# A change to a kernel

A Trainium2 kernel in raw Bass. Each change is traced through the code before it is run; then its result is given, and at the end why.

## The inputs

From the reference program:

~~~python
kernel_name = 'mk_flamingo_gated_d2_seqx_r8_5a418d'
~~~

The reference program's inputs, by name, type and shape:

~~~text
x: float32 [64, 64, 128]
ctx_1024: float32 [64, 64, 128]
mask_BxSxS2_ik1: int32 [64, 64, 64]
g_xattn: float32 [2]
g_ffn: float32 [2]
L0_xattn_w_q: float32 [128, 128]
L0_xattn_b_q: float32 [128]
L0_xattn_w_k: float32 [128, 128]
L0_xattn_b_k: float32 [128]
L0_xattn_w_v: float32 [128, 128]
L0_xattn_b_v: float32 [128]
L0_xattn_w_o: float32 [128, 128]
L0_xattn_b_o: float32 [128]
L0_ffn_Wg: float32 [8, 128]
L0_ffn_W1: float32 [8, 128, 512]
L0_ffn_b1: float32 [8, 512]
L0_ffn_W2: float32 [8, 512, 128]
L0_ffn_b2: float32 [8, 128]
L1_xattn_in_proj_weight: float32 [128, 384]
L1_xattn_in_proj_bias: float32 [384]
L1_xattn_out_proj_weight: float32 [128, 128]
L1_xattn_out_proj_bias: float32 [128]
L1_ffn_w_router: float32 [128, 16]
L1_ffn_w_fc: float32 [16, 128, 64]
L1_ffn_w_gate: float32 [16, 128, 64]
L1_ffn_w_proj: float32 [16, 64, 128]
~~~

## The kernel

This version passes the check below. Parts that the changes do not touch are left out, as marked.

~~~python
from contextlib import ExitStack
import concourse.bass as bass
from concourse import mybir
F32 = mybir.dt.float32
BF16 = mybir.dt.bfloat16
I32 = mybir.dt.int32
U32 = mybir.dt.uint32
ALU = mybir.AluOpType
ACT = mybir.ActivationFunctionType
X = mybir.AxisListType.X
B, S, D = 64, 64, 128
H, DK = 16, 8
HP = H // 2
VW = 2 + 2 * DK
P = 128
NT = B * S // P
E0, HID0 = 8, 512
NC0 = HID0 // P
REGION = B * S + P
MAX_TILES = NT + E0 - 1
ROWS = E0 * REGION + (MAX_TILES - NT) * P
E1, HID1 = 16, 64
CAP = 2 * S // E1
SLOTS = E1 * CAP
EPS = 1e-5
SCALE = DK ** -0.5
# ... lines 27 to 33 left out
def pipeline(eng, steps, count):
    most = max(skew for _, skew in steps)
    least = min(0, min(skew for _, skew in steps))
    first = most + 2 + most % 2
    last = count + least
    last -= (last - first) % 2
    def alone(n):
        for step, skew in steps:
# ... lines 42 to 45 left out
    with eng.Fori(0, (last - first) // 2) as i:
        for u in range(2):
            for step, skew in steps:
# ... lines 49 to 52 left out
def wait(eng, sem, value):
    if not (isinstance(value, int) and value <= 0):
        eng.wait_ge(sem, value)
# ... lines 56 to 59 left out
        self.eng, self.sem, self.base, self.n, self.k = eng, sem, t * n, n, 0
    def __call__(self, ins, alone=False):
        self.k += 1
        assert self.k <= self.n
        ins.then_inc(self.sem, 1)
        self.eng.wait_ge(self.sem, self.base + self.k)
        if alone:
            apart(self.eng)
Q = 4
NQ = NT // Q
def run(steps):
    first = min(skew for _, _, skew in steps)
    last = max(skew for _, _, skew in steps)
    for n in range(first, NT + last):
        for step, every, skew in steps:
            if (n - skew) % every == 0 and 0 <= n - skew < NT:
                step((n - skew) // every)
def attention(nc, layer, x_all, w, dram, r, hook):
    with ExitStack() as ctx:
        def sb(name, shape, dt=F32):
            return ctx.enter_context(nc.sbuf_tensor(f"{name}_{layer}", shape, dt))
        def ps(name, shape, dt=F32):
            return ctx.enter_context(nc.psum_tensor(f"{name}_{layer}", shape, dt))
        def sem(name):
            return ctx.enter_context(nc.semaphore(f"{name}_{layer}"))
        masked = layer == 0
        E = E0 if masked else E1
        RING = 16
        ctx_in = sb("ctx_in", [P, 2, Q, D])
        mask_in = sb("mask_in", [P, 2, Q, S], I32)
        mask_zero = sb("mask_zero", [P, Q, S])
        mask_all = sb("mask_all", [P, Q])
        mask_value = sb("mask_value", [P, Q])
        mask_bias = sb("mask_bias", [P, 2, Q, S], BF16)
        stats = sb("stats", [P, 6])
        mv = sb("mv", [P, 2, Q, 2])
        rstd = sb("rstd", [P, 2, Q])
        shift = sb("shift", [P, 2, Q])
        xn = sb("xn", [P, Q, D])
        xnT = sb("xnT", [P, Q, P])
# ... lines 100 to 106 stand in the diff
        rden = sb("rden", [P, 2 * HP, 2])
        av = sb("av", [P, Q, D])
        avT = sb("avT", [P, Q, P])
        maxes = sb("maxes", [P, 2, H])
        r_stats = sb("r_stats", [P, 6])
        r_mv = sb("r_mv", [P, 2, Q, 2])
        r_rstd = sb("r_rstd", [P, 2, Q])
        r_shift = sb("r_shift", [P, 2, Q])
        r_xn = sb("r_xn", [P, RING, D]) if masked else r["xn"]
        r_xnT = sb("r_xnT", [P, Q, P])
        S_ps = [ps("S_ps0", [P, HP, S]), ps("S_ps1", [P, HP, S])]
# ... lines 118 to 123 left out
        V_ps = Q_ps[:, :, :].rearrange("p u (b j d) -> p u b j d", b=2, j=HP)
        A_ps = ps("A_ps", [P, 512])
        AV = A_ps[:, 0:2 * HP * VW].rearrange("p (m c) -> p m c", c=VW)
# ... lines 127 to 135 left out
        ln_ready = sem("ln_ready")
        xn_ready = sem("xn_ready")
        bo_added = sem("bo_added")
        x_turned = sem("x_turned")
        xnT_ready = sem("xnT_ready")
        ctx_turned = sem("ctx_turned")
        ctxT_ready = sem("ctxT_ready")
        q_made = sem("q_made")
        qT_ready = sem("qT_ready")
        k_made = sem("k_made")
        kT_ready = sem("kT_ready")
# ... lines 147 to 153 stand in the diff
        probs_turned = sem("probs_turned")
        probT_ready = sem("probT_ready")
        av_made = sem("av_made")
        rden_ready = sem("rden_ready")
        divided = sem("divided")
        av_turned = sem("av_turned")
        avT_ready = sem("avT_ready")
        y_made = sem("y_made")
        y_added = sem("y_added")
        r_bn_done = sem("r_bn_done")
        r_stats_ready = sem("r_stats_ready")
# ... lines 165 to 171 left out
        if masked:
# ... lines 173 to 178 left out
            picked = sb("r_picked", [P, Q, E])
            row = sb("r_row", [P, RING], I32)
            choose_chain = sem("choose_chain")
            chosen_ready = sem("chosen_ready")
            ranked = sem("ranked")
            rows_chain = sem("rows_chain")
            counted = sem("counted")
            rows_ready = sem("rows_ready")
            scattered = [sem(f"scattered{k}") for k in range(4)]
        else:
            fetched = [sem(f"fetched{k}") for k in range(4)]
# ... lines 190 to 196 stand in the diff
                    sp.dma_start(x_all[:, q * Q * D:(q + 1) * Q * D].rearrange("p (u d) -> p u d", u=Q),
                                 dram["x"][rows, :].rearrange("(u p) d -> p u d", p=P)).then_inc(x_in[q % 2], 16)
                wait(sp, ctx_turned, q - 1)
                sp.dma_start(ctx_in[:, q % 2, :, :], dram["ctx"][rows, :].rearrange("(u p) d -> p u d", p=P)).then_inc(ctx_loaded[q % 2], 16)
                if masked:
                    wait(sp, mask_made, q - 1)
                    sp.dma_start(mask_in[:, q % 2, :, :], dram["mask"][rows, :].rearrange("(u p) k -> p u k", p=P)).then_inc(mask_loaded[q % 2], 16)
# ... lines 204 to 209 stand in the diff
                if t >= 4:
                    pool.wait_ge(fetched[t % 4], 16 * (t // 4))
                pool.indirect_dma_start(x_all[:, t * D:(t + 1) * D], None, r["expert_out"],
# ... lines 213 to 218 stand in the diff
                    half = slice(s * S, (s + 1) * S)
                    nc.gpsimd.memset(v_blk[half, :, :, :, :, s:s + 1], 1.0).then_inc(zeroed, 1)
                pool.wait_ge(zeroed, 3)
            def norm(q):
                pool.wait_ge(ln_stats, Q * (q + 1))
                wait(pool, xn_ready, Q * (q - 1))
                nc.gpsimd.tensor_tensor(mv[:, q % 2, :, 1], mv[:, q % 2, :, 1], w["eps"][:, :], ALU.add).then_inc(ln_rstd, 1)
                pool.wait_ge(ln_rstd, 3 * q + 1)
                nc.gpsimd.tensor_scalar(mv[:, q % 2, :, 0], mv[:, q % 2, :, 0], -1.0, None, ALU.mult).then_inc(ln_rstd, 1)
                nc.gpsimd.tensor_tensor(rstd[:, q % 2, :], mv[:, q % 2, :, 1], w["minus_half"][:, :], ALU.pow).then_inc(ln_rstd, 1)
                pool.wait_ge(ln_rstd, 3 * q + 3)
                nc.gpsimd.tensor_tensor(shift[:, q % 2, :], mv[:, q % 2, :, 0], rstd[:, q % 2, :], ALU.mult).then_inc(ln_ready, 1)
            def add_bias(q):
# ... lines 232 to 247 stand in the diff
                nc.gpsimd.tensor_tensor(r_mv[:, q % 2, :, 1], r_mv[:, q % 2, :, 1], w["eps"][:, :], ALU.add).then_inc(r_rstd_ready, 1)
                pool.wait_ge(r_rstd_ready, 3 * q + 1)
                nc.gpsimd.tensor_scalar(r_mv[:, q % 2, :, 0], r_mv[:, q % 2, :, 0], -1.0, None, ALU.mult).then_inc(r_rstd_ready, 1)
                nc.gpsimd.tensor_tensor(r_rstd[:, q % 2, :], r_mv[:, q % 2, :, 1], w["minus_half"][:, :], ALU.pow).then_inc(r_rstd_ready, 1)
                pool.wait_ge(r_rstd_ready, 3 * q + 3)
                nc.gpsimd.tensor_tensor(r_shift[:, q % 2, :], r_mv[:, q % 2, :, 0], r_rstd[:, q % 2, :], ALU.mult).then_inc(r_ready, 1)
            def scatter(t):
                pool.wait_ge(rows_ready, t // Q + 1)
                if t >= 4:
# ... lines 257 to 263 stand in the diff
                for s in scattered:
                    pool.wait_ge(s, 16 * NT // 4)
            else:
                for t in range(Q):
                    fetch(t)
                clear()
                for t in range(Q, 2 * Q):
                    fetch(t)
                run(steps + [(lambda t: fetch(t + 2 * Q) if t + 2 * Q < NT else None, 1, -8)])
        @block.scalar
        def _(act):
            def normed(t):
# ... lines 276 to 278 left out
                nc.scalar.activation(xn[:, u, :], x_all[:, t * D:(t + 1) * D], ACT.Identity, bias=shift[:, q % 2, u:u + 1],
                                     scale=rstd[:, q % 2, u:u + 1]).then_inc(xn_ready, 1)
            def xnT_out(q):
                act.wait_ge(x_turned, q + 1)
                wait(act, q_made, q)
                nc.scalar.copy(xnT[:, :, :], X_ps[:, :, :]).then_inc(xnT_ready, 1)
            def ctxT_out(q):
                act.wait_ge(ctx_turned, q + 1)
                wait(act, v_made, 2 * (q - 1))
                nc.scalar.copy(ctxT[:, q % 2, :, :], X_ps[:, :, :]).then_inc(ctxT_ready, 1)
            def q_out(q):
                act.wait_ge(q_made, q + 1)
                wait(act, scored, Q * (q - 1))
# ... lines 292 to 298 stand in the diff
                    act.wait_ge(v_made, 2 * q + h + 1)
                    act.wait_ge(zeroed, 3)
                    wait(act, av_made, Q * (q - 2) + 2 * h + 2)
                    for s in range(2):
                        half = slice(s * S, (s + 1) * S)
                        last = nc.scalar.copy(v_blk[half, q % 2, 2 * h:2 * h + 2, :, :, 2 + s * DK:2 + (s + 1) * DK].rearrange("p u b j d -> p (u b j) d"),
                                              V_ps[half, 2 * h:2 * h + 2, :, :, :].rearrange("p u b j d -> p (u b j) d"))
                    last.then_inc(v_ready, 1)
                return step
            def exp(g):
                def step(t):
# ... lines 310 to 317 left out
            def r_normed(t):
                q, u = t // Q, t % Q
                act.wait_ge(r_ready, q + 1)
                if masked and t >= RING:
                    act.wait_ge(scattered[t % 4], 16 * ((t - RING) // 4 + 1))
                to = r_xn[:, t % RING, :] if masked else r_xn[:, t * D:(t + 1) * D]
                nc.scalar.activation(to, x_all[:, t * D:(t + 1) * D], ACT.Identity, bias=r_shift[:, q % 2, u:u + 1],
# ... lines 325 to 332 left out
            steps = [(xnT_out, Q, -4), (r_xnT_out, Q, 17), (ctxT_out, Q, -5), (avT_out, Q, 6), (v_out(0), Q, -1), (v_out(1), Q, 0)]
            if not masked:
                steps += [(keep_logits, Q, 18)]
            run(steps + [(exp(0), 1, 0), (q_out, Q, -4), (k_out, Q, -3), (normed, 1, -8), (r_normed, 1, 12)] + hook["act"] + [(exp(1), 1, 0)])
        @block.vector
        def _(dve):
            def maximum(g):
                def step(t):
                    heads = slice(g * HP, (g + 1) * HP)
                    dve.wait_ge(scored, t + 1)
                    nc.vector.tensor_reduce(maxes[:, t % 2, heads], S_ps[g][:, :, :], X, ALU.max).then_inc(max_ready, 1)
                return step
            def subtract(g):
                def step(t):
                    heads = slice(g * HP, (g + 1) * HP)
                    dve.wait_ge(max_ready, 2 * t + g + 1)
                    wait(dve, probs_turned, 2 * (t - 2) + g + 1)
                    nc.vector.tensor_tensor(
                        prob[:, t % 2, heads, :], S_ps[g][:, :, :],
                        maxes[:, t % 2, heads].unsqueeze(2).to_broadcast([P, HP, S]), ALU.subtract).then_inc(shifted, 1)
                return step
            def divide(p):
# ... lines 355 to 359 left out
                nc.vector.tensor_tensor(av[:, 2 * h:2 * h + 2, :].rearrange("p u (j r d) -> p (u j) r d", j=HP, r=2),
                                        AV[:, :, 2:].rearrange("p m (r d) -> p m r d", r=2),
                                        rden[:, :, :].unsqueeze(3).to_broadcast([P, 2 * HP, 2, DK]),
                                        ALU.mult).then_inc(divided, 1)
            def add(q):
                xq = x_all[:, q * Q * D:(q + 1) * Q * D].rearrange("p (u d) -> p u d", u=Q)
# ... lines 366 to 368 left out
            def stat(t):
                if masked:
# ... lines 371 to 374 left out
                nc.vector.bn_stats(stats[:, :], x_all[:, t * D:(t + 1) * D]).then_inc(bn_done, 1)
# ... lines 376 to 379 left out
            def r_stat(t):
                dve.wait_ge(y_added, t // Q + 1)
                wait(dve, r_stats_ready, t)
                nc.vector.bn_stats(r_stats[:, :], x_all[:, t * D:(t + 1) * D]).then_inc(r_bn_done, 1)
# ... lines 384 to 387 left out
            def mask(q):
# ... lines 389 to 392 left out
                step(nc.vector.tensor_scalar(mask_value[:, :], mask_all[:, :], ALL_MASKED, MASKED, ALU.mult, ALU.add))
                wait(dve, scored, Q * (q - 1))
                nc.vector.tensor_tensor(mask_bias[:, q % 2, :, :], mask_zero[:, :, :],
                                        mask_value[:, :].unsqueeze(2).to_broadcast([P, Q, S]), ALU.mult).then_inc(mask_made, 1)
            def choose(q):
# ... lines 398 to 401 left out
                step(nc.vector.tensor_tensor(same[:, :, :], LOG, most[:, :].unsqueeze(2).to_broadcast(each), ALU.is_equal))
                step(nc.vector.tensor_tensor(level[:, :, :], same[:, :, :],
                                             r["from_last"][:, E1 - E:E1].unsqueeze(1).to_broadcast(each), ALU.mult))
                step(nc.vector.tensor_reduce(first[:, :], level[:, :, :], X, ALU.max))
                wait(dve, ranked, q)
                nc.vector.tensor_tensor(chosen[:, :, :], level[:, :, :], first[:, :].unsqueeze(2).to_broadcast(each),
                                        ALU.is_equal).then_inc(chosen_ready, 1)
            def rows(q):
# ... lines 410 to 412 left out
                step(nc.vector.tensor_tensor(place[:, :, :], RANK[:, 0:Q, :], r["start"][:, :].unsqueeze(1).to_broadcast([P, Q, E]), ALU.add))
                nc.vector.tensor_tensor(r["start"][:, :], r["start"][:, :], RANK[:, Q, :], ALU.add).then_inc(counted, 1)
                step(nc.vector.tensor_tensor(picked[:, :, :], place[:, :, :], chosen[:, :, :], ALU.mult))
# ... lines 416 to 420 left out
            steps = [(maximum(0), 1, 0), (subtract(0), 1, 0), (maximum(1), 1, 0), (subtract(1), 1, 0),
                     (divide, 2, 3), (add, Q, 6), (stat, 1, -12), (r_stat, 1, 8), (aggregate, 1, -12), (r_aggregate, 1, 8)]
            if masked:
                steps += [(choose, Q, 18), (rows, Q, 19), (mask, Q, -4)]
            run(steps)
        @block.tensor
        def _(pe):
            ident = w["ident"]
            def turn_x(q):
                pe.wait_ge(xn_ready, Q * (q + 1))
                pe.wait_ge(ctxT_ready, q + 1)
                if masked:
# ... lines 433 to 436 left out
            def turn_ctx(q):
                pe.wait_ge(ctx_loaded[q % 2], 16 * (q // 2 + 1))
                wait(pe, xnT_ready, q)
                wait(pe, chosen_ready if masked else logits_read, q - 5)
# ... lines 441 to 443 left out
            def turn_r(q):
                pe.wait_ge(r_xn_ready, Q * (q + 1))
                pe.wait_ge(xnT_ready, min(q + 6, NQ))
                if masked:
                    wait(pe, counted, q)
                for u in range(Q):
                    t = q * Q + u
                    from_ = r_xn[:, t % RING, :] if masked else r_xn[:, t * D:(t + 1) * D]
# ... lines 452 to 458 left out
            def rank(q):
                pe.wait_ge(chosen_ready, q + 1)
                pe.wait_ge(ctxT_ready, min(q + 7, NQ))
                nc.tensor.matmul(RANK[:, 0:Q, :], r["before"][:, :], chosen[:, :, :], start=True, stop=False, skip_group_check=True)
                for u in range(Q):
                    last = nc.tensor.matmul(RANK[:, u + 1:Q + 1, :], r["ones"][:, :],
                                            chosen[:, u:u + 1, :].to_broadcast([P, Q - u, E]), start=False, stop=u == Q - 1,
# ... lines 466 to 475 left out
            def project_v(h):
                def step(q):
                    pe.wait_ge(kT_ready, q + 1)
                    wait(pe, v_ready, 2 * q + h)
                    wv = w["wv"][:, :].rearrange("p (j r d) -> p j r d", j=HP, r=2)
                    for u in (2 * h, 2 * h + 1):
                        for b in range(2):
                            for s in range(2):
                                last = nc.tensor.matmul(V_ps[s * S:(s + 1) * S, u, b, :, :], ctxT[:, q % 2, u, b * S:(b + 1) * S],
                                                        wv[:, :, s, :], start=True, stop=True, skip_group_check=True)
                    last.then_inc(v_made, 1)
                return step
# ... lines 488 to 494 stand in the diff
                    for g in range(2):
                        nc.tensor.matmul(S_ps[g][:, :, :], w["ident_bf"][:, :],
                                         mask_bias[:, q % 2, u, :].unsqueeze(1).to_broadcast([P, HP, S]),
                                         start=True, stop=False, skip_group_check=True)
                for b in range(2):
# ... lines 500 to 506 stand in the diff
                def step(t):
                    pe.wait_ge(shifted, 2 * t + g + 1)
                    wait(pe, probT_ready, 2 * (t - 1) + g + 1)
                    for j in range(4):
                        pair = prob[:, t % 2, 8 * g + 2 * j:8 * g + 2 * j + 2, :].rearrange("p r k -> p (r k)")
                        last = nc.tensor.transpose(T_ps[g][:, j, :], pair, ident[:, :])
                    last.then_inc(probs_turned, 1)
                return step
            def attend(t):
                q, u = t // Q, t % Q
                pe.wait_ge(v_ready, t // 2 + 1)
                wait(pe, divided, t // 2)
                pe.wait_ge(probT_ready, 2 * t + 2)
                for j in range(HP):
                    for b in range(2):
                        last = nc.tensor.matmul(AV[b * S:(b + 1) * S, t % 2 * HP + j, :], probT[:, t % 2, j, b * S:(b + 1) * S],
# ... lines 523 to 535 left out
            steps = [(turn_probs(0), 1, 0), (project_q, Q, -4), (project_k, Q, -3), (output, Q, 6)]
            if masked:
                steps += [(rank, Q, 19)]
            run(steps + [(score, 1, -1), (turn_probs(1), 1, 0), (attend, 1, 1), (turn_ctx, Q, -6), (turn_x, Q, -5), (turn_av, 2, 3),
                         (turn_r, Q, 16), (logit, Q, 17), (project_v(0), Q, -2), (project_v(1), Q, -1)])
def assign1(nc, r, tg):
    with ExitStack() as ctx:
        def sb(name, shape, dt=F32):
            return ctx.enter_context(nc.sbuf_tensor("a1_" + name, shape, dt))
        def sem(name):
            return ctx.enter_context(nc.semaphore("a1_" + name))
        ALL = [P, NT, E1]
# ... lines 548 to 565 left out
        R_ps = [ctx.enter_context(nc.psum_tensor(f"a1_R_ps{n}", [P, NT, E1], F32)) for n in range(2)]
        X_ps = [ctx.enter_context(nc.psum_tensor(f"a1_X_ps{n}", [P, 512], F32)) for n in range(2)]
# ... lines 568 to 577 left out
        block = ctx.enter_context(nc.Block())
        vec = nc.vector
        @block.vector
        def _(dve):
            step = Chain(dve, chain, 0, 40)
            experts = r["iota"][:, 0:E1].unsqueeze(1).to_broadcast(ALL)
            def over_experts(ap):
                return ap.unsqueeze(2).to_broadcast(ALL)
            left = r["logits"]
            for k in range(2):
                step(vec.tensor_reduce(most[:, k, :], left[:, :, :], X, ALU.max))
                step(vec.tensor_tensor(same[:, :, :], left[:, :, :], over_experts(most[:, k, :]), ALU.is_equal))
                step(vec.tensor_tensor(level[:, :, :], same[:, :, :], r["from_last"][:, :].unsqueeze(1).to_broadcast(ALL), ALU.mult))
# ... lines 591 to 593 left out
                if k == 0:
                    step(vec.scalar_tensor_tensor(rest[:, :, :].rearrange("p t e -> p (t e)"), chosen[:, 0, :, :].rearrange("p t e -> p (t e)"), -3e38,
                                                  left[:, :, :].rearrange("p t e -> p (t e)"), ALU.mult, ALU.add))
# ... lines 597 to 599 left out
            for k in range(2):
                dve.wait_ge(ranked, k + 1)
                step(vec.tensor_tensor(picked[:, :, :], R_ps[k][:, :, :], chosen[:, k, :, :], ALU.mult))
                step(vec.tensor_reduce(rank[:, k, :], picked[:, :, :], X, ALU.add))
            step(vec.tensor_scalar(base[:, :, :], first[:, :, :], -float(CAP), r["batch_slot"][:, 0:1], ALU.mult, ALU.add))
            step(vec.scalar_tensor_tensor(r["slot"][:, :, :], rank[:, :, :], float(CAP - 1), base[:, :, :], ALU.min, ALU.add))
            step(vec.tensor_scalar(over[:, :, :], rank[:, :, :], float(CAP), 4.0 * SLOTS, ALU.is_ge, ALU.mult))
# ... lines 607 to 610 left out
            step(vec.tensor_scalar(r["prob"][:, 0, :], r["prob"][:, 0, :], tg[:, 3:4], None, ALU.mult))
# ... lines 612 to 623 left out
        def _(pool):
# ... lines 625 to 629 left out
        def _(act):
# ... lines 631 to 639 left out
        def _(pe):
            for k in range(2):
                pe.wait_ge(chosen_ready, k + 1)
                last = nc.tensor.matmul(R_ps[k][:, :, :], r["before"][:, :], chosen_bf[:, k, :, :], start=True, stop=k == 0)
                if k == 0:
                    last.then_inc(ranked, 1)
            nc.tensor.matmul(R_ps[1][:, :, :], r["ones"][:, :], chosen_bf[:, 0, :, :], start=False, stop=True).then_inc(ranked, 1)
            def move(T):
                pe.wait_ge(matrix, T.t + 1)
                pe.wait_ge(staged, T.t + 1)
                wait(pe, moved_out, T.t - 1)
                nc.tensor.matmul(X_ps[T.par][:, 0:2 * SLOTS], xn_now[:, T.par, :], dispatch[:, T.par, :], start=True,
                                 stop=True).then_inc(moved, 1)
            pipeline(pe, [(move, 0)], NT)
def experts0(nc, r):
    with ExitStack() as ctx:
        def sb(name, shape, dt=F32):
            return ctx.enter_context(nc.sbuf_tensor("f0_" + name, shape, dt))
        def ps(name, shape, dt=F32):
            return ctx.enter_context(nc.psum_tensor("f0_" + name, shape, dt))
        def sem(name):
            return ctx.enter_context(nc.semaphore("f0_" + name))
        w1, w2, b1, b2, weights_in = (r["f0"][n] for n in ("w1", "w2", "b1", "b2", "in"))
        zeros = sb("zeros", [P, D])
        counts = sb("counts", [P, E0])
        filled = sb("filled", [P, E0], I32)
        over = sb("over", [P, E0, NT])
        tiles = sb("tiles", [P, E0])
        ends = sb("ends", [P, E0])
# ... lines 669 to 683 left out
        rows = sb("rows", [P, 2, D])
# ... lines 685 to 701 left out
        vec, pool, act, pe, sp = nc.vector, nc.gpsimd, nc.scalar, nc.tensor, nc.sync
        block = ctx.enter_context(nc.Block())
        @block.vector
        def _(dve):
            step = Chain(dve, chain, 0, 20)
            vec.memset(zeros[:, :], 0.0).then_inc(zeroed, 1)
            step(vec.tensor_copy(filled[:, :], r["start"][:, :]))
            step(vec.tensor_tensor(counts[:, :], r["start"][:, :], r["region"][:, :], ALU.subtract))
            step(vec.tensor_tensor(over[:, :, :], counts[:, :].unsqueeze(2).to_broadcast([P, E0, NT]),
                                   r["edges"][:, :].unsqueeze(1).to_broadcast([P, E0, NT]), ALU.is_gt))
            step(vec.tensor_reduce(tiles[:, :], over[:, :, :], X, ALU.add))
            step(vec.tensor_tensor(ends_of[:, :, :], tiles[:, :].unsqueeze(1).to_broadcast([P, E0, E0]),
                                   r["upto"][:, :].rearrange("p (a b) -> p a b", a=E0), ALU.mult))
            step(vec.tensor_reduce(ends[:, :], ends_of[:, :, :], X, ALU.add))
            step(vec.tensor_tensor(passed[:, :, :], r["tile_no"][:, :].unsqueeze(2).to_broadcast([P, MAX_TILES, E0]),
                                   ends[:, :].unsqueeze(1).to_broadcast([P, MAX_TILES, E0]), ALU.is_ge))
            step(vec.tensor_tensor(behind[:, :, :], passed[:, :, :],
                                   tiles[:, :].unsqueeze(1).to_broadcast([P, MAX_TILES, E0]), ALU.mult))
# ... lines 720 to 722 left out
            step(vec.tensor_scalar(first[:, :], first[:, :], float(P), None, ALU.mult))
            step(vec.scalar_tensor_tensor(first[:, :], n_passed[:, :], float(REGION), first[:, :], ALU.mult, ALU.add))
            step(vec.tensor_copy(row_tab[:, :], first[:, :]))
            step(vec.tensor_scalar(expert_tab[:, :], n_passed[:, :], float(E0 - 1), None, ALU.min))
            step(vec.tensor_scalar(closer[:, :], tiles[:, :], float(P), -float(REGION), ALU.mult, ALU.add))
            step(vec.tensor_tensor(beyond[:, :, :], r["row_all"][:, :].unsqueeze(2).to_broadcast([P, NT, E0 - 1]),
                                   r["region"][:, 1:E0].unsqueeze(1).to_broadcast([P, NT, E0 - 1]), ALU.is_ge))
            step(vec.tensor_tensor(beyond[:, :, :], beyond[:, :, :],
                                   closer[:, 0:E0 - 1].unsqueeze(1).to_broadcast([P, NT, E0 - 1]), ALU.mult))
            step(vec.tensor_reduce(moved[:, :], beyond[:, :, :], X, ALU.add))
            vec.tensor_tensor(r["row_int"][:, :], r["row_all"][:, :], moved[:, :], ALU.add).then_inc(table, 1)
            def bias(T):
# ... lines 735 to 737 left out
                vec.tensor_tensor(hid[:, T.par, :, :], H_ps[T.par][:, :, :],
                                  b1[:, bass.ds(e, 1), :].rearrange("p a c -> p (a c)").unsqueeze(2).to_broadcast([P, NC0, P]),
# ... lines 740 to 749 left out
        def _(sp):
            sp.wait_ge(zeroed, 1)
            sp.dma_start(r["sorted"][E0 * REGION:ROWS, :].rearrange("(n p) d -> p n d", p=P),
                         zeros[:, :].unsqueeze(1).to_broadcast([P, MAX_TILES - NT, D])).then_inc(rows_zeroed, 16)
            sp.wait_ge(chain, 1)
            for e in range(0, E0, 2):
                row = sp.value_load(filled[0:1, e:e + 1], min_val=0, max_val=ROWS - P)
                sp.dma_start(r["sorted"][bass.ds(row, P), :], zeros[:, :]).then_inc(rows_zeroed, 16)
            sp.wait_ge(table, 1)
            sp.wait_ge(rows_zeroed, 16 * (E0 + 1))
            def load(T):
                row = sp.value_load(row_tab[0:1, bass.ds(T.t, 1)], min_val=0, max_val=ROWS - P)
                wait(sp, turned, T.t - 1)
                sp.dma_start(rows[:, T.par, :], r["sorted"][bass.ds(row, P), :]).then_inc(rows_in[T.par], 16)
            def store(T):
                sp.wait_ge(y_out, T.t + 1)
                sp.dma_start(r["expert_out"][bass.ds(T.t * P, P), :], done[:, T.par, :]).then_inc(stored[T.par], 16)
            pipeline(sp, [(load, 0), (store, 6)], MAX_TILES)
            sp.wait_ge(stored[0], 16 * ((MAX_TILES + 1) // 2))
            sp.wait_ge(stored[1], 16 * (MAX_TILES // 2))
        @block.gpsimd
        def _(pool):
            def weights(T):
                e = pool.value_load(expert_tab[0:1, bass.ds(T.t, 1)], min_val=0, max_val=E0 - 1)
                wait(pool, hidden, T.t - 1)
                pool.tensor_copy(w1_now[:, T.par, :], w1[:, bass.ds(e, 1), :].rearrange("p a c -> p (a c)")).then_inc(w1_ready, 1)
            pool.wait_ge(table, 1)
            pool.wait_ge(weights_in, 16 * 4)
            pipeline(pool, [(weights, 0)], MAX_TILES)
        @block.scalar
        def _(act):
            def turn_out(T):
                act.wait_ge(turned, T.t + 1)
                wait(act, hidden, T.t - 1)
                nc.scalar.copy(rowsT[:, T.par, :], T_ps[T.par][:, 0:P]).then_inc(turned_out, 1)
            def gelu(T):
                act.wait_ge(biased, T.t + 1)
                nc.scalar.activation(hid[:, T.par, :, :], hid[:, T.par, :, :], ACT.Gelu).then_inc(gelu_done, 1)
            act.wait_ge(zeroed, 1)
            act.wait_ge(chain, 1)
            for e in range(1, E0, 2):
                row = act.value_load(filled[0:1, e:e + 1], min_val=0, max_val=ROWS - P)
                act.dma_start(r["sorted"][bass.ds(row, P), :], zeros[:, :]).then_inc(rows_zeroed, 16)
            pipeline(act, [(gelu, 2), (turn_out, 0)], MAX_TILES)
        @block.tensor
        def _(pe):
            def turn(T):
                pe.wait_ge(rows_in[T.par], (T.half + 1) * 16)
                wait(pe, turned_out, T.t - 1)
                nc.tensor.transpose(T_ps[T.par][:, 0:P], rows[:, T.par, :], r["ident"][:, :]).then_inc(turned, 1)
# ... lines 800 to 819 left out
def experts1(nc, r, outT):
    N = B * CAP
    with ExitStack() as ctx:
        def sb(name, shape, dt=F32):
            return ctx.enter_context(nc.sbuf_tensor("f1_" + name, shape, dt))
        def sem(name):
            return ctx.enter_context(nc.semaphore("f1_" + name))
        gate, fc, proj, weights_in = (r["f1"][n] for n in ("gate", "fc", "proj", "in"))
        silu = sb("silu", [P, 2, N])
        hid = sb("hid", [P, 2, N])
        G_ps = [ctx.enter_context(nc.psum_tensor(f"f1_G_ps{n}", [P, N], F32)) for n in range(2)]
        F_ps = [ctx.enter_context(nc.psum_tensor(f"f1_F_ps{n}", [P, N], F32)) for n in range(2)]
        O_ps = [ctx.enter_context(nc.psum_tensor(f"f1_O_ps{n}", [P, N], F32)) for n in range(2)]
# ... lines 833 to 837 left out
        block = ctx.enter_context(nc.Block())
        PAIRS = E1 // 2
        @block.vector
        def _(dve):
            for q in range(PAIRS):
                dve.wait_ge(silu_done, q + 1)
                wait(dve, down, 2 * (q - 1))
                nc.vector.tensor_tensor(hid[:, q % 2, :], F_ps[q % 2][:, :], silu[:, q % 2, :], ALU.mult).then_inc(hid_ready, 1)
        @block.scalar
        def _(act):
# ... lines 848 to 859 left out
        def _(pe):
            pe.wait_ge(weights_in, 16 * 4)
            for q in range(PAIRS + 1):
# ... lines 863 to 870 left out
                if q > 0:
                    pe.wait_ge(hid_ready, q)
                    for e in (2 * q - 2, 2 * q - 1):
                        wait(pe, out_done, e - 1)
                        nc.tensor.matmul(O_ps[e % 2][:, :], proj[:, e, :], hid[:, (q - 1) % 2, :], start=True,
                                         stop=True).then_inc(down, 1)
def collect(nc, r, x_all, outT, out):
    with ExitStack() as ctx:
        def sb(name, shape, dt=F32):
            return ctx.enter_context(nc.sbuf_tensor("c_" + name, shape, dt))
        def sem(name):
            return ctx.enter_context(nc.semaphore("c_" + name))
# ... lines 883 to 890 left out
        T_ps = [ctx.enter_context(nc.psum_tensor(f"c_T_ps{n}", [P, 512], F32)) for n in range(2)]
        Y_ps = [ctx.enter_context(nc.psum_tensor(f"c_Y_ps{n}", [P, 512], F32)) for n in range(2)]
# ... lines 893 to 898 left out
        block = ctx.enter_context(nc.Block())
        @block.gpsimd
        def _(pool):
# ... lines 902 to 906 left out
        def _(act):
# ... lines 908 to 914 left out
        def _(pe):
# ... lines 916 to 934 left out
        def _(dve):
            def add(T):
                dve.wait_ge(y_ready, T.t + 1)
                wait(dve, stored[T.par], T.half * 16)
                nc.vector.scalar_tensor_tensor(final[:, T.par, :], Y_ps[T.par][:, 0:D], r["prob"][:, 0, bass.ds(T.t, 1)],
                                               x_all[:, bass.ds(T.t * D, D)], ALU.mult, ALU.add).then_inc(y_out, 1)
            def second_choice(T):
                wait(dve, matrix, T.t - 1)
                nc.vector.tensor_scalar(one[:, T.par, :], r["iota"][:, :], r["slot"][:, 1, bass.ds(T.t, 1)],
                                        r["prob"][:, 1, bass.ds(T.t, 1)], ALU.is_equal, ALU.mult).then_inc(one_ready, 1)
# ... lines 945 to 951 left out
        def _(sp):
            def store(T):
                sp.wait_ge(y_out, T.t + 1)
                sp.dma_start(out[bass.ds(T.t * P, P), :], final[:, T.par, :]).then_inc(stored[T.par], 16)
            pipeline(sp, [(store, 0)], NT)
            for s in stored:
                sp.wait_ge(s, 16 * NT // 2)
def setup(nc, d, tg, w0, w1, columns, rows):
    with ExitStack() as own:
        def sem(name):
            return own.enter_context(nc.semaphore(name))
        bv_rows = own.enter_context(nc.sbuf_tensor("bv_rows", [P, 2, P], F32))
        B_ps = [own.enter_context(nc.psum_tensor(f"B_ps{n}", [P, 512], F32)) for n in range(2)]
# ... lines 965 to 970 left out
        block = own.enter_context(nc.Block())
        @block.sync
        def _(sp):
            sp.dma_start(rows[:, :], d["rows"].partition_broadcast(P)).then_inc(rows_in, 16)
            sp.dma_start(columns[1][:, :], d["columns1"]).then_inc(loaded, 16)
        @block.gpsimd
        def _(pool):
            for what in d["zeros"]:
                nc.gpsimd.memset(what[:, :, :], 0.0)
        @block.scalar
        def _(act):
            act.dma_start(columns[0][:, :], d["columns0"]).then_inc(loaded, 16)
            act.wait_ge(rows_in, 16)
            nc.scalar.activation(tg[:, :], w0["gates"][:, :], ACT.Tanh).then_inc(tanh_done, 1)
        @block.tensor
        def _(pe):
            for n, w in enumerate((w0, w1)):
# ... lines 988 to 991 left out
        def _(dve):
            nc.vector.memset(w0["minus_half"][:, :], -0.5)
            nc.vector.memset(w0["eps"][:, :], EPS)
# ... lines 995 to 997 left out
            for n, w in enumerate((w0, w1)):
                nc.vector.tensor_copy(bv_rows[:, n, :], w["bv"].to_broadcast([P, P])).then_inc(bv_laid, 1)
            for n, w in enumerate((w0, w1)):
# ... lines 1001 to 1003 left out
                nc.vector.tensor_scalar(w["wo"][:, :], w["wo"][:, :], tg[:, n:n + 1], None, ALU.mult)
                nc.vector.tensor_scalar(w["bo"][:, :], w["bo"][:, :], tg[:, n:n + 1], None, ALU.mult)
            for to, what in d["casts"]:
                nc.vector.tensor_copy(to, what)
IN_COLUMNS = [[("wq", D), ("wk", D), ("wv", D), ("wo", D), ("bq", 1), ("bk", 1), ("bv", 1), ("ident", P), ("head_rows", HP),
# ... lines 1009 to 1011 left out
IN_ROWS = [("gates", 4), ("bo0", D), ("bo1", D), ("iota", 2 * SLOTS), ("from_last", E1),
           ("start", E0), ("region", E0), ("edges", NT), ("upto", E0 * E0), ("tile_no", MAX_TILES)]
def width(parts):
    return sum(n for _, n in parts)
# ... lines 1016 to 1021 left out
def program(nc, d, out):
    with ExitStack() as ctx:
        def sb(name, shape, dt=F32):
            return ctx.enter_context(nc.sbuf_tensor(name, shape, dt))
        x_all = sb("x_all", [P, NT * D])
        tg = sb("tg", [P, 4])
        rows = sb("row_constants", [P, width(IN_ROWS)])
        columns = [sb(f"columns{n}", [P, width(IN_COLUMNS[n])]) for n in range(2)]
        w0 = cut(columns[0], IN_COLUMNS[0])
        w0.update(cut(rows, IN_ROWS))
        w1 = dict(w0)
        w1.update(cut(columns[1], IN_COLUMNS[1]))
        w0.update(bo=w0["bo0"], minus_half=sb("minus_half", [P, Q]), eps=sb("eps", [P, Q]), ident_bf=sb("ident_bf", [P, P], BF16))
        w1.update(bo=w0["bo1"], minus_half=w0["minus_half"], eps=w0["eps"])
        r0 = dict(w0)
        for name, shape, dt in (("before0_bf", [P, P], BF16), ("before1_bf", [P, P], BF16), ("ones1_bf", [P, P], BF16),
                                ("ones_bf", [P, P], BF16), ("row_all", [P, NT], F32), ("row_int", [P, NT], I32)):
            r0[name] = sb(name, shape, dt)
        r0["sorted"] = nc.dram_tensor("sorted_rows", (ROWS, D), F32, kind="Internal").ap()
        r0["expert_out"] = nc.dram_tensor("expert_out", (MAX_TILES * P, D), F32, kind="Internal").ap()
        r1 = dict(r0)
        r0.update(before=r0["before0_bf"], ones=r0["ones_bf"], router=r0["router0"])
        r1.update(before=r0["before1_bf"], ones=r0["ones1_bf"], router=r0["router1"])
        d["casts"] = [(w0["ident_bf"][:, :], w0["ident"][:, :]), (r0["before0_bf"][:, :], r0["before0"][:, :]),
                      (r0["before1_bf"][:, :], r0["before1"][:, :]), (r0["ones1_bf"][:, :], r0["ones1"][:, :])]
        d["ones_bf"] = r0["ones_bf"]
        f1 = r1["f1"] = {"in": ctx.enter_context(nc.semaphore("f1_weights_in"))}
        for name, shape in (("gate", [P, E1, HID1]), ("fc", [P, E1, HID1]), ("proj", [P, E1, D])):
            f1[name] = sb("f1_" + name, shape)
        d["zeros"] = [f1["proj"]]
        setup(nc, d, tg, w0, w1, columns, rows)
        with ExitStack() as own:
            f0 = r0["f0"] = {"in": own.enter_context(nc.semaphore("f0_weights_in"))}
            for name, shape in (("w1", [P, E0, HID0]), ("w2", [P, E0, NC0, D]), ("b1", [P, E0, NC0]), ("b2", [P, E0, D])):
                f0[name] = own.enter_context(nc.sbuf_tensor("f0_" + name, shape, F32))
            experts = [(f0["w1"][:, :, :], d["W1"].rearrange("e d h -> d e h"), f0["in"]),
                       (f0["b1"][:, :, :], d["b1"], f0["in"]),
                       (f0["b2"][:, :, :], d["b2"].partition_broadcast(P), f0["in"]),
                       (f0["w2"][:, :, :, :], d["W2"].rearrange("e (c p) d -> p e c d", p=P), f0["in"])]
            def scale_out(t):
                if t < E0:
                    what = f0["w2"][:, t, :, :]
                elif t < E0 + 2:
                    what = f0["b2"][:, 4 * (t - E0):4 * (t - E0) + 4, :]
                else:
                    return
                nc.scalar.wait_ge(f0["in"], 16 * 4)
                nc.scalar.activation(what, what, ACT.Identity, scale=tg[:, 2:3])
            attention(nc, 0, x_all, w0, d, r0, {"experts": experts, "act": [(scale_out, 1, 4)]})
            experts0(nc, r0)
        for name in ("slot", "sent", "prob"):
            r1[name] = sb(name, [P, 2, NT])
        r1["logits"] = sb("logits1", [P, NT, E1])
        with ExitStack() as own:
            r1["slotsT"] = own.enter_context(nc.sbuf_tensor("slotsT", [P, E1, B, CAP], F32))
            experts = [(f1["gate"][:, :, :], d["w_gate"].rearrange("e d h -> d e h"), f1["in"]),
                       (f1["fc"][:, :, :], d["w_fc"].rearrange("e d h -> d e h"), f1["in"])]
            experts += [(f1["proj"][half * HID1:(half + 1) * HID1, half:E1:2, :],
                         d["w_proj"].rearrange("(a two) h d -> two h a d", two=2)[half], f1["in"]) for half in range(2)]
            with ExitStack() as kept:
                r1["xn"] = kept.enter_context(nc.sbuf_tensor("xn_all", [P, NT * D], F32))
                attention(nc, 1, x_all, w1, d, r1, {"experts": experts, "act": []})
                assign1(nc, r1, tg)
            outT = own.enter_context(nc.sbuf_tensor("outT", [P, B, E1, CAP], F32))
            experts1(nc, r1, outT)
            collect(nc, r1, x_all, outT, out)
def kernel(**inputs):
    import numpy as np
    import concourse.bacc as bacc
    from concourse import mybir as my
    from concourse.bass_utils import run_bass_kernel_spmd as run
    nc = bacc.Bacc("TRN2", target_bir_lowering=False, num_devices=1)
    i = {k: np.asarray(v) for k, v in inputs.items()}
    T = B * S
    arrays = {
        "x": i["x"].reshape(T, D), "ctx": i["ctx_1024"].reshape(T, D), "mask": i["mask_BxSxS2_ik1"].reshape(T, S),
# ... lines 1098 to 1107 left out
    columns, rows = parts[0], parts[2]
    p = np.arange(P)
    columns["ident"] = np.eye(P, dtype=np.float32)
    columns["head_rows"] = (p[:, None] // DK % HP == np.arange(HP)[None, :]).astype(np.float32)
    row, col = p[:, None], p[None, :]
    same = row // S == col // S
# ... lines 1114 to 1116 left out
    columns["batch_slot"] = (row // S * SLOTS + E1 * CAP).astype(np.float32)
    rows["from_last"] = E1 - np.arange(E1, dtype=np.float32)
    rows["iota"] = np.arange(2 * SLOTS, dtype=np.float32)
    rows["start"] = rows["region"] = np.arange(E0, dtype=np.float32) * REGION
    rows["edges"] = np.arange(NT, dtype=np.float32) * P
    rows["upto"] = np.tril(np.ones((E0, E0), np.float32)).ravel()
    rows["tile_no"] = np.arange(MAX_TILES, dtype=np.float32)
# ... lines 1124 to 1127 left out
    arrays["rows"] = np.concatenate([rows[name].reshape(k) for name, k in IN_ROWS])
# ... lines 1129 to 1137 left out
    return r.results[0]["out_0"].reshape(B, S, D)
~~~

## The check

Each version is built for the chip and then run in the instruction-level simulator with its race detector on. The run must end, and the outputs must be finite and agree with the reference within bounds. A version can fail by a data race, a semaphore race, a deadlock, NaN or inf, wrong values, a read of memory that it has not written, or a refusal by the build. The simulator fills memory that was never written with NaN and refuses most reads of bytes that still belong to an earlier tile. The race detector takes semaphore waits and drains, with what follows from them, as order. Queue order serves between TensorE's matmuls and transposes, except in the row-tile case below; on another engine it does not order a compute instruction's write after an earlier compute instruction's read, whatever the distance. It also counts as data races, when nothing orders them, two engines on one PSUM bank and 32-partition quadrant, reads included; two matmuls from different row tiles of one tiling mode into one bank and quadrant; and two Pool instructions in which different Q7 cores both read or both write the same 16 partitions, the cores being counted from each operand's start partition. A wait on an engine's compute instruction covers its earlier compute instructions. Most reads of SBUF or PSUM bytes last written under another tensor's name are refused, padding included.

## Change 1, to the kernel above

~~~diff
--- before.py
+++ after.py
@@ -100,7 +100,7 @@
         ctxT = sb("ctxT", [P, 2, Q, P])
         qT = sb("qT", [P, 2, Q, P])
         kT = sb("kT", [P, 2, Q, P])
-        k_blk = sb("k_blk", [P, 2, 2, HP, S])
+        k_blk = sb("k_blk", [P, 2, Q, 2, HP, S])
         v_blk = sb("v_blk", [P, 2, Q, 2, HP, VW])
         prob = sb("prob", [P, 2, H, S])
         probT = sb("probT", [P, 2, HP, P])
@@ -147,7 +147,8 @@
         v_made = sem("v_made")
         v_ready = sem("v_ready")
         zeroed = sem("zeroed")
-        kblk_ready = sem("kblk_ready")
+        k_cleared = sem("k_cleared")
+        kblk_ready = [sem("kblk_ready0"), sem("kblk_ready1")]
         scored = sem("scored")
         max_ready = sem("max_ready")
         shifted = sem("shifted")
@@ -190,7 +191,7 @@
         block = ctx.enter_context(nc.Block())
         @block.sync
         def _(sp):
-            for q in range(NQ):
+            def load(q):
                 rows = slice(q * Q * P, (q + 1) * Q * P)
                 if masked:
                     wait(sp, ln_stats, Q * (q - 1))
@@ -204,6 +205,21 @@
                 if q == 1:
                     for to, what, done in hook["experts"]:
                         sp.dma_start(to, what).then_inc(done, 16)
+            def blocks(q):
+                sp.wait_ge(k_cleared, 1)
+                sp.wait_ge(kT_ready, q + 1)
+                wait(sp, scored, Q * (q - 1))
+                for h in range(HP):
+                    for g in range(2):
+                        head = slice(g * S + h * DK, g * S + (h + 1) * DK)
+                        sp.dma_start(k_blk[head, q % 2, :, :, h, :].rearrange("p u b k -> p (u b) k"),
+                                     kT[head, q % 2, :, :].rearrange("p u (b k) -> p (u b) k", b=2)).then_inc(kblk_ready[q % 2], 16)
+            load(0)
+            load(1)
+            for q in range(NQ):
+                blocks(q)
+                if q + 2 < NQ:
+                    load(q + 2)
         @block.gpsimd
         def _(pool):
             def fetch(t):
@@ -213,6 +229,7 @@
                                         bass.IndirectOffsetOnAxis(ap=r["row_int"][:, t:t + 1], axis=0),
                                         compute_op=ALU.add).then_inc(fetched[t % 4], 16)
             def clear():
+                nc.gpsimd.memset(k_blk[:, :, :, :, :, :], 0.0).then_inc(k_cleared, 1)
                 nc.gpsimd.memset(v_blk[:, :, :, :, :, :], 0.0).then_inc(zeroed, 1)
                 pool.wait_ge(zeroed, 1)
                 for s in range(2):
@@ -232,16 +249,6 @@
                 xq = x_all[:, q * Q * D:(q + 1) * Q * D].rearrange("p (u d) -> p u d", u=Q)
                 pool.wait_ge(xn_ready, Q * (q + 1))
                 nc.gpsimd.tensor_tensor(xq, xq, w["bo"][:, :].unsqueeze(1).to_broadcast([P, Q, D]), ALU.add).then_inc(bo_added, 1)
-            def blocks(t):
-                q, u = t // Q, t % Q
-                pool.wait_ge(kT_ready, q + 1)
-                wait(pool, scored, t - 1)
-                for b in range(2):
-                    last = nc.gpsimd.tensor_tensor(
-                        k_blk[:, t % 2, b, :, :],
-                        kT[:, q % 2, u, b * S:(b + 1) * S].unsqueeze(1).to_broadcast([P, HP, S]),
-                        w["head_rows"][:, :].unsqueeze(2).to_broadcast([P, HP, S]), ALU.mult)
-                last.then_inc(kblk_ready, 1)
             def r_norm(q):
                 pool.wait_ge(r_stats_ready, Q * (q + 1))
                 wait(pool, r_xn_ready, Q * (q - 1))
@@ -257,7 +264,7 @@
                     pool.wait_ge(scattered[t % 4], 16 * (t // 4))
                 pool.indirect_dma_start(r["sorted"], bass.IndirectOffsetOnAxis(ap=row[:, t % RING:t % RING + 1], axis=0),
                                         r_xn[:, t % RING, :], None).then_inc(scattered[t % 4], 16)
-            steps = [(norm, Q, -8), (r_norm, Q, 12), (blocks, 1, -2), (add_bias, Q, -4)]
+            steps = [(norm, Q, -8), (r_norm, Q, 12), (add_bias, Q, -4)]
             if masked:
                 clear()
                 run(steps + [(scatter, 1, 20)])
@@ -292,7 +299,7 @@
                 nc.scalar.activation(qT[:, q % 2, :, :], Q_ps[:, :, :], ACT.Identity, bias=w["bq"][:, 0:1]).then_inc(qT_ready, 1)
             def k_out(q):
                 act.wait_ge(k_made, q + 1)
-                wait(act, kblk_ready, Q * (q - 1))
+                wait(act, kblk_ready[q % 2], 16 * 2 * HP * (q // 2))
                 nc.scalar.activation(kT[:, q % 2, :, :], Q_ps[:, :, :], ACT.Identity, bias=w["bk"][:, 0:1]).then_inc(kT_ready, 1)
             def v_out(h):
                 def step(q):
@@ -488,7 +495,7 @@
             def score(t):
                 q, u = t // Q, t % Q
                 pe.wait_ge(qT_ready, q + 1)
-                pe.wait_ge(kblk_ready, t + 1)
+                pe.wait_ge(kblk_ready[q % 2], 16 * 2 * HP * (q // 2 + 1))
                 wait(pe, shifted, 2 * t)
                 if masked:
                     pe.wait_ge(mask_made, q + 1)
@@ -500,7 +507,7 @@
                     for g in range(2):
                         rows = slice(g * S, (g + 1) * S)
                         last = nc.tensor.matmul(S_ps[g][b * S:(b + 1) * S, :, :], qT[rows, q % 2, u, b * S:(b + 1) * S],
-                                                k_blk[rows, t % 2, b, :, :], start=not masked, stop=True,
+                                                k_blk[rows, q % 2, u, b, :, :], start=not masked, stop=True,
                                                 skip_group_check=True)
                 last.then_inc(scored, 1)
             def turn_probs(g):
~~~

### Trace

1. Hunks in order.
 - `k_blk` grows from `[P, 2, 2, HP, S]` to `[P, 2, Q, 2, HP, S]`, slotted by q%2.
 - `k_cleared` is new, and `kblk_ready` becomes two semaphores.
 - The SP loop over q becomes a function `load(q)`.
 - SP gains `blocks(q)`: 16 DMAs from `kT` to `k_blk`. The new order is load(0), load(1), then blocks(q), load(q+2).
 - Pool `clear()` gains a memset of `k_blk`.
 - Pool `blocks(t)` is removed, with its waits on `kT_ready` and `scored`, and it leaves `steps`.
 - `k_out` and `score` wait on the new semaphores, and `score` reads `k_blk[rows, q % 2, u, b, :, :]`.

2. Space. `k_blk` was 2*2*8*64*4 = 8192 bytes per partition and is now 32768, a growth of 24576. In layer 1 the printed attention tiles sum to about 90 KB. Outside them stand `x_all` 16384, `f1` 16384, `slotsT` 32768, `xn_all` 16384, and logits plus slot tables about 3 KB. The constant columns and rows are partly unseen, roughly 12 KB. The total is near 186 KB. The Trainium skill gives about 208 KiB (212,992 bytes) usable on trn2, so some 25 KB remain. Nothing printed overflows.

3. Are the DMA patterns legal? The destination `k_blk[head, q % 2, :, :, h, :]` is [8,4,2,64]. u steps 1024 elements and b steps 512, so (u b) merges into 8 steps of 512. The source `kT[head, q % 2, :, :]` is [8,4,128], split into [8,8,64]. Both are 8 partitions by 512 fp32 elements, SBUF to SBUF, with a contiguous last dim and partitions from dim 0 only. The start partition g*64+h*8 stays in its half. The operands are legal.

4. Are the zeros there before the first read? `memset(k_blk[...], 0.0).then_inc(k_cleared, 1)` is waited on by SP before the first copy. `score` waits for all 16 copies, 16*2*HP = 256 for q=0, so it follows the memset too. Head h in half g gets rows g*64+h*8 onward in column block h. The other blocks keep zero, which reproduces the old `head_rows` mask. No later DMA touches the off-head zeros.

5. Semaphore counts. Sixteen DMAs share `kblk_ready[q % 2]`, and the Trainium skill warns that intermediate values of a shared DMA semaphore prove nothing. Score for q=0 waits 256, q=1 waits 256 on the other semaphore, q=2 waits 512, q=7 waits 1024. Each is the full total of everything issued so far on that semaphore, because blocks(q+2) waits `scored` at Q*(q+1), which follows score's own wait. No partial count is used.

6. Slot reuse. blocks(2) waits `scored` >= 4, so scores 0 to 3 have finished reading slot 0. k_out(2) waits `kblk_ready[0]` >= 256, so the copies of blocks(0) have read `kT` slot 0. These replace the waits of the removed Pool step, and the buffers themselves are protected.

7. Next question: can SP wait in `blocks` while its later `load` is needed to end that wait? The queue takes waits in program order. SP issues load(0), load(1), blocks(0), load(2), blocks(1), load(3). So load(3) is issued only after `sp.wait_ge(kT_ready, q + 1)` with q=1 passes, i.e. `kT_ready` >= 2, which needs k_out(0) and k_out(1).

8. First trip, blocks(0) in layer 0. In `run`, a step with skew s runs item i at n = i*every + s. k_out(0) is at n = -3 on the scalar engine. Before it stand normed(0..4), the last at n=-4, which needs norm(1) and hence `ln_stats` 8, i.e. stat(0..7). These need only load(0) and load(1). stat(8) at n=-4 on the vector engine waits for load(2), but nothing before k_out(0) needs stat(8). `kT_ready` reaches 1, blocks(0) goes through, and load(2) starts its `x` transfer before its `mask_made` wait. This trip closes.

9. Second trip, blocks(1) and load(3).
 - Vector engine: `(stat, 1, -12)` puts stat(12) at n=0. It reads `x_all` tile 12, the first tile of q=3, which only load(3) writes in layer 0. The waiting lines under `if masked:` are left out, but `bn_stats` on tile 12 cannot be correct before that data has landed, and in the passing code the DMA must be ordered before this read. So stat(12) waits on load(3), directly or through an earlier wait.
 - Scalar engine: `(k_out, Q, -3)` puts k_out(1) at n=1. In the list `[(exp(0), 1, 0), (q_out, Q, -4), (k_out, Q, -3), ...`, exp(0) for t=1 also runs at n=1 and stands ahead of k_out(1).
 - exp(0) for t=1 consumes what `turn_probs(0)` puts into `T_ps[0]`. Its own waits are left out, but it must follow the transpose. That transpose for t=1 has `pe.wait_ge(shifted, 2 * t + g + 1)` = 3.
 - `shifted` 3 is subtract(0) for t=1, on the vector engine at n=1, and so after stat(12) at n=0 in the same in-order queue.

10. Closing the loop: SP in blocks(1) waits for k_out(1); k_out(1) is behind exp(0)(1); that needs turn_probs(0)(1); that needs subtract(0)(1); that is behind stat(12); that needs load(3); that is behind blocks(1) on SP. Could `kT_ready` reach 2 otherwise? Its only printed increment is in `k_out`, once per q. Could stat(12)'s data come from an earlier load? load(2) covers rows 1024 to 1535, tiles 8 to 11 only. Neither escape holds, so it is a cycle on every schedule.

11. In the old code load(3) waited only on `ln_stats` 8, `ctx_turned` 2 and `mask_made` 2. The `x` transfer came right after the first of these, which stat(7) at n=-5 satisfies, so prefetch ran ahead of the K path. The new order ties it to K of quad 1.

12. Remaining places. Pool's two memsets in `clear()` go to different tensors, each core on its own 16 partitions, so they add no core conflict. In layer 1 `x_all` comes by Pool fetches, so this particular loop is absent there, but layer 0 runs first. No race stands out in what runs before the stall: blocks(0) copies are disjoint and waited on in full.

13. Weighing: space, operands, zeroing and counts hold. The cycle of steps 9 and 10 is certain and comes early in layer 0, around t=1. The forecast is that the kernel stops there with SP, scalar, tensor and vector engines waiting on each other.

Verdict before the run: it deadlocks (chance of passing: 4 in 100).

### Result

The version deadlocked.

~~~text
DeadlockException: Deadlock detected!
simulate(): machine quiescent with 7 timeline(s) still parked — deadlock:
  Core 0: SP waits for ACT, ACT waits for PE, PE waits for DVE, DVE waits for SP.
  The program has branches, so an instruction said to be still to come may never run.
  Core 0: SP is stuck at I-146 (DMACopy, kernel.py:215): kT_ready_0 (Sem129) is 1 and must be >= 2. ACT I-669 (Activation, kernel.py:303) would add 1, but comes 1 instruction after I-667, where ACT is stuck; 6 more instructions would add to it.
  Core 0: ACT is stuck at I-667 (Activation, kernel.py:319): probs_turned_0 (Sem139) is 2 and must be >= 3. PE I-2324 (Matmult, kernel.py:519) would add 1, but comes 4 instructions after I-2320, where PE is stuck; 61 more instructions would add to it.
  Core 0: PE is stuck at I-2320 (EventSemaphore, just before kernel.py:519): shifted_0 (Sem138) is 2 and must be >= 3. DVE I-1305 (TensorTensor, kernel.py:357) would add 1, but comes 9 instructions after I-1289, where DVE is stuck; 61 more instructions would add to it.
  Core 0: DVE is stuck at I-1289 (EventSemaphore, just before kernel.py:382): x_in1_0 (Sem109) is 16 and must be >= 32. SP I-163 (DMACopy, kernel.py:198) would add 16, but comes 16 instructions after I-146, where SP is stuck; 2 more instructions would add to it.
  Core 0: PL is stuck at I-341 (EventSemaphore, just before kernel.py:242): ln_stats_0 (Sem117) is 12 and must be >= 16. DVE I-1293 (BNStatsAggregate, kernel.py:386) would add 1, but comes 3 instructions after I-1289, where DVE is stuck; 19 more instructions would add to it.
~~~

## Trying a fix

Steps 9 and 10 found this cycle. SP at kT_ready_0 1 of 2 is blocks(1), ACT at probs_turned_0 is exp(0) for t=1, PE at shifted_0 is its transpose, and DVE at x_in1_0 16 of 32 lacks load(3). The repair must issue load(q + 2) before blocks(q).

~~~diff
--- before.py
+++ after.py
@@ -218,7 +218,7 @@
             load(1)
             for q in range(NQ):
-                blocks(q)
                 if q + 2 < NQ:
                     load(q + 2)
+                blocks(q)
         @block.gpsimd
         def _(pool):
~~~

load(3) now follows only blocks(0), whose k_out(0) is at n=-3, ahead of stat(12) at n=0; later quads keep that distance. The new risk is the mask_made wait of load(q + 2) ahead of blocks(q). It needs mask(q) at n=4q-4, whose stat(4q+8) needs only the x transfer already issued, and whose maximum and subtract need scores of quad q-1. Counts and space stay. A hidden race remains possible but unlikely. Chance of passing: 89 in 100.

The patched version stopped with an error in the simulator.

~~~text
RuntimeError: Attempt to wait on semaphore #105 c_y_out but uncleared and last updated by weights_in
~~~

### A second try, on top of the first

The deadlock is gone: the run now gets past both attention layers to a wait on c_y_out in collect, so the first cause and patch held, and a fault it hid shows. Semaphore #105 went to c_y_out although an earlier use, weights_in, left it counted up and never cleared. Names come and go with each ExitStack; the likely reading is that numbers are handed out onward and return to used ones once the unused ones run out. Change 1 adds k_cleared and a second kblk_ready, two more per attention call, four in all, before collect. A repair has to give back all four. zeroed can cover the new memset. One kblk_ready can serve if SP waits for the earlier 16 * 2 * HP * q before issuing blocks(q).

~~~diff
--- before.py
+++ after.py
@@ -148,6 +148,5 @@
         v_ready = sem("v_ready")
         zeroed = sem("zeroed")
-        k_cleared = sem("k_cleared")
-        kblk_ready = [sem("kblk_ready0"), sem("kblk_ready1")]
+        kblk_ready = sem("kblk_ready")
         scored = sem("scored")
         max_ready = sem("max_ready")
@@ -207,5 +206,6 @@
                         sp.dma_start(to, what).then_inc(done, 16)
             def blocks(q):
-                sp.wait_ge(k_cleared, 1)
+                sp.wait_ge(zeroed, 3)
+                wait(sp, kblk_ready, 16 * 2 * HP * q)
                 sp.wait_ge(kT_ready, q + 1)
                 wait(sp, scored, Q * (q - 1))
@@ -214,5 +214,5 @@
                         head = slice(g * S + h * DK, g * S + (h + 1) * DK)
                         sp.dma_start(k_blk[head, q % 2, :, :, h, :].rearrange("p u b k -> p (u b) k"),
-                                     kT[head, q % 2, :, :].rearrange("p u (b k) -> p (u b) k", b=2)).then_inc(kblk_ready[q % 2], 16)
+                                     kT[head, q % 2, :, :].rearrange("p u (b k) -> p (u b) k", b=2)).then_inc(kblk_ready, 16)
             load(0)
             load(1)
@@ -230,5 +230,5 @@
                                         compute_op=ALU.add).then_inc(fetched[t % 4], 16)
             def clear():
-                nc.gpsimd.memset(k_blk[:, :, :, :, :, :], 0.0).then_inc(k_cleared, 1)
+                nc.gpsimd.memset(k_blk[:, :, :, :, :, :], 0.0)
                 nc.gpsimd.memset(v_blk[:, :, :, :, :, :], 0.0).then_inc(zeroed, 1)
                 pool.wait_ge(zeroed, 1)
@@ -300,5 +300,5 @@
             def k_out(q):
                 act.wait_ge(k_made, q + 1)
-                wait(act, kblk_ready[q % 2], 16 * 2 * HP * (q // 2))
+                wait(act, kblk_ready, 16 * 2 * HP * (q - 1))
                 nc.scalar.activation(kT[:, q % 2, :, :], Q_ps[:, :, :], ACT.Identity, bias=w["bk"][:, 0:1]).then_inc(kT_ready, 1)
             def v_out(h):
@@ -496,5 +496,5 @@
                 q, u = t // Q, t % Q
                 pe.wait_ge(qT_ready, q + 1)
-                pe.wait_ge(kblk_ready[q % 2], 16 * 2 * HP * (q // 2 + 1))
+                pe.wait_ge(kblk_ready, 16 * 2 * HP * (q + 1))
                 wait(pe, shifted, 2 * t)
                 if masked:
~~~

The number of semaphores returns to that of the passing kernel, so c_y_out should get its old number. The memset of k_blk precedes those counted by zeroed, and a wait on them covers it. Copies of blocks(q) start only once all 256 * q earlier counts are in, so every wait counts landed quads only. The added SP wait depends on SP's own issued copies and closes no cycle. New is a final count of 2048; a limit on it would fail the run. Chance of passing: 87 in 100.

The patched version passed the check.

The pass confirms that both faults are gone; the patched version was not run on a chip. The run tested the six edits together, so none is proven alone, and the reading of how semaphore numbers are handed out rests on lines not shown. The try's sentence that a repair has to give back all four names is stronger than the runs show: giving back fewer, or clearing the reused semaphore, was not tried. The block copies by DMA stay. Given up is the overlap of two quads' copies, and SP waits for `zeroed` 3 where 1 would already cover the `k_blk` memset.

## Why change 1 failed

SP takes its waits in program order, so a load issued behind a wait must not be what ends that wait; the rule comes from the code and the first message. Before the change SP only loaded, and load(3) never waited for `kT_ready`. A chip would be harmed too: the Trainium skill's page on debugging hangs lists an unsatisfiable set of semaphore waits as a cause of a hang (not run on one).

The second fault has its own rule, which comes from the second message: a semaphore number that an earlier name left raised and uncleared may not be waited on under a new name. The passing kernel was probably protected by its smaller number of names. That the added names set it off is likely, since the allocator and the clearing are not shown; the last pass agrees with it.

The trace in hindsight. The forecast was right about the deadlock, by the real cause. Steps 9 and 10 decided it. Step 9 inferred the waits of stat and exp(0), which are left out; the message's `x_in1` and `probs_turned` counts settle both. Its "which only load(3) writes in layer 0" is too strong: add_bias(3) rewrites the same tiles, but at n=8, after stat(12), so the chain stands.

Step 11, "which stat(7) at n=-5 satisfies", is false: the message shows `ln_stats` raised by BNStatsAggregate, so aggregate(7), also at n=-5, satisfies it. Step 12, "Pool's two memsets in `clear()` go to different tensors", is false: there are four, one on `k_blk` and three on `v_blk`.

Step 2's total used an estimate of partly unseen constants; the simulator ran, so space did not stop the build. The trace counted bytes but not semaphores: step 1 notes the new ones without adding them up over both layers, so it missed the fault that the first try uncovered.

To carry over. When waits on a compute result are put on the queue that also issues prefetch loads, run the skews by hand: check that each load is issued ahead of any wait whose producer lies, through other engines' in-order queues, behind the reader of that load. Count added semaphores over the whole program as well as added bytes.
